# A change to a kernel

A Trainium2 kernel in raw Bass. Each change is traced through the code before it is run; then its result is given, and at the end why.

## The inputs

The reference program's inputs, by name, type and shape:

~~~text
x: float32 [32, 256, 256]
ctx_1024: float32 [32, 77, 256]
mask_1xSxS2_ff0: float32 [1, 256, 77]
g_xattn: float32 [2]
g_ffn: float32 [2]
L0_xattn_kernel_q: float32 [1, 1, 256, 256]
L0_xattn_kernel_k: float32 [1, 1, 256, 256]
L0_xattn_kernel_v: float32 [1, 1, 256, 256]
L0_xattn_bias_q: float32 [256]
L0_xattn_bias_k: float32 [256]
L0_xattn_bias_v: float32 [256]
L0_ffn_k0: bool [512, 1024]
L0_ffn_k1: bool [1024, 1024]
L0_ffn_k2: bool [1024, 256]
L0_ffn_s0: float32 []
L0_ffn_s1: float32 []
L0_ffn_s2: float32 []
L1_xattn_Wq: float32 [256, 256]
L1_xattn_Wkv: float32 [32, 256]
L1_xattn_Wc: float32 [256, 256]
L1_ffn_gate_w: float32 [256, 64]
L1_ffn_shared_gate_w: float32 [256, 1]
L1_ffn_shared_gate_up_w: float32 [256, 1024]
L1_ffn_shared_down_w: float32 [512, 256]
L1_ffn_expert_gate_up_w: float32 [64, 256, 256]
L1_ffn_expert_down_w: float32 [64, 128, 256]
~~~

## The kernel

This version passes the check below. Parts that the changes do not touch are left out, as marked.

~~~python
from contextlib import ExitStack
import numpy as np
import concourse.bass as bass
from concourse import mybir
F32 = mybir.dt.float32
F16 = mybir.dt.float16
BF16 = mybir.dt.bfloat16
I32 = mybir.dt.int32
U32 = mybir.dt.uint32
U8 = mybir.dt.uint8
ALU = mybir.AluOpType
ACT = mybir.ActivationFunctionType
AX = mybir.AxisListType.X
P = 128
NB, S, D = 32, 256, 256
S2 = 77
T2, C2 = S // P, D // P
F = 1024
FK = F // P
# ... lines 20 to 25 stand in the diff
NT = NB * S
XR = D + E
TW = XR + 1
# ... lines 29 to 35 stand in the diff
PARTS = [(k, h, h * S2 - k * P) for k in range(PC) for h in range(HC) if -S2 < h * S2 - k * P < P]
def parts_of(k):
    mine = [i for i, part in enumerate(PARTS) if part[0] == k]
    return slice(mine[0], mine[-1] + 1), PARTS[mine[0]][1], PARTS[mine[-1]][1]
# ... lines 40 to 45 left out
        self.sem, self.per = sem, per
    def nth(self, j, b):
        return b * self.per + j + 1
class Steps:
    def __init__(self, eng, sem, per):
        self.eng, self.sem, self.per = eng, sem, per
    def start(self, b):
        self.base, self.k = b * self.per, 0
# ... lines 54 to 57 left out
    def wait(self):
        self.eng.wait_ge(self.sem, self.base + self.k)
    def end(self):
        assert self.k == self.per, (self.k, self.per)
def build(nc, x, ctxT, maskT, g_xattn, g_ffn, wq0, wk0, wv0, bq0, bk0, bv0, k0, k1, k2, s0, s1, s2,
          wqT1, wkvT1, wcT1, gates_w, sgu_w, sdown_w, e_wts, out, table):
    es = ExitStack()
    with es:
        def sb(name, shape, dt=F32):
            return es.enter_context(nc.sbuf_tensor(name, shape, dt))
        def sem(name):
            return es.enter_context(nc.semaphore(name))
# ... lines 70 to 74 left out
        ps_lg = es.enter_context(nc.psum_tensor("ps_lg", [P, 2, 512], F32))
        ps_pt0 = es.enter_context(nc.psum_tensor("ps_pt0", [P, 512], F32))
        ps_m = es.enter_context(nc.psum_tensor("ps_m", [P, 512], F32))
        ps_tr = es.enter_context(nc.psum_tensor("ps_tr", [P, 512], F32))
        ps_yo = es.enter_context(nc.psum_tensor("ps_yo", [P, 512], F32))
        ps_pt = [ps_pt0, ps_yo]
        ps_turned = [ps_tr] * 5
        ps_eg = [ps_tr, ps_m]
        ps_row, ps_carried = ps_pt0, ps_yo
        def turned(k):
            return ps_pt[k % 2][:, 0:len(TURNED[k % 2]) * P].rearrange("p (c n) -> p c n", n=P)
        def two(ap):
            return ap[:, :].rearrange("p (a n) -> p a n", a=2)
# ... lines 88 to 99 stand in the diff
        spare = sb("spare", [P, 2])
        sc = sb("sc", [P, 16])
        G0X, F0, G1X, G1F = (sc[:, i:i + 1] for i in range(4))
        raw = sb("raw", [P, 7])
# ... lines 104 to 116 left out
        wb0, wb1, wb2 = (held[:, i:j].bitcast(F16).rearrange("p (c n) -> p c n", c=c)
                         for i, j, c in zip(places[4:7], places[5:8], (C2, FK, FK)))
        assert 8 * EW <= places[4] and 16 * EW <= places[7]
        wq_h, wq_l = sb("wq_h", [P, C2, D], F16), sb("wq_l", [P, C2, D], F16)
        wk_h, wk_l = sb("wk_h", [P, C2, D], F16), sb("wk_l", [P, C2, D], F16)
        VN = D + DH
        wv_h, wv_l = sb("wv_h", [P, C2, VN], F16), sb("wv_l", [P, C2, VN], F16)
        wkr_h, wkr_l = sb("wkr_h", [P, C2, P], F16), sb("wkr_l", [P, C2, P], F16)
        wp_h, wp_l = sb("wp_h", [P, C2, D], F16), sb("wp_l", [P, C2, D], F16)
        wc_h, wc_l = sb("wc_h", [P, C2, D], F16), sb("wc_l", [P, C2, D], F16)
# ... lines 127 to 131 left out
        mT = sb("mT", [S2, S])
        x0 = sb("x0", [P, T2, D])
        ctx = sb("ctx", [P, C2, S2])
        ctx_h, ctx_l = sb("ctx_h", [P, C2, P], F16), sb("ctx_l", [P, C2, P], F16)
        xn = [sb(f"xn{i}", [P, T2, D]) for i in range(3)]
        xt_h = [sb(f"xt{i}_h", [P, C2, S], F16) for i in range(4)]
        xt_l = [sb(f"xt{i}_l", [P, C2, S], F16) for i in range(4)]
# ... lines 139 to 143 left out
        q32 = sb("q32", [P, C2, S])
# ... lines 145 to 148 left out
        kr32 = sb("kr32", [P, S2])
        s32 = sb("s32", [S2, S])
        l32 = sb("l32", [S2, S])
        o32 = sb("o32", [P, T2, D])
        x1 = sb("x1", [P, T2, D])
        x1_kept = sb("x1_kept", [P, T2, D])
        h0_h, h0_l = sb("h0_h", [P, FK, S], F16), sb("h0_l", [P, FK, S], F16)
        h1_h, h1_l = sb("h1_h", [P, FK, S], F16), sb("h1_l", [P, FK, S], F16)
# ... lines 157 to 170 stand in the diff
        vb = sb("vb", [P, len(PARTS), 2, VW], F16)
        rmax = [sb(f"rmax{i}", [P, HC]) for i in range(2)]
        p32 = sb("p32", [P, PC * P])
        pt_h, pt_l = sb("pt_h", [P, PC, P], F16), sb("pt_l", [P, PC, P], F16)
        rden = sb("rden", [P, HC])
        att = sb("att", [P, T2, D])
        at_h, at_l = sb("at_h", [P, C2, S], F16), sb("at_l", [P, C2, S], F16)
# ... lines 178 to 180 left out
        th = sb("th", [P, IS // P, S])
        ga = sb("ga", [P, 4, S])
        ac = sb("ac", [P, SK, S])
        ac_h, ac_l = sb("ac_h", [P, SK, S], F16), sb("ac_l", [P, SK, S], F16)
# ... lines 185 to 191 left out
        chosen = sb("chosen", [P, T2, E], F16)
# ... lines 193 to 216 left out
        consts2 = sem("consts2")
# ... lines 218 to 232 left out
        q_rdy, q_ev, s_rdy, s_ev, l_ok = sem("q_rdy"), sem("q_ev"), sem("s_rdy"), sem("s_ev"), sem("l_ok")
        sv_rdy, sv_ev, x1_ok = sem("sv_rdy"), sem("sv_ev"), sem("x1_ok")
        l0_rdy, l0_hi, l0_lo = (many(n, FK // 2) for n in ("l0_rdy", "l0_hi", "l0_lo"))
# ... lines 236 to 242 stand in the diff
        cnt_rdy, mrow_ok, vc_ok = sem("cnt_rdy"), sem("mrow_ok"), sem("vc_ok")
        lg_rdy, z_ok, p_ok = (many(n, 4) for n in ("lg_rdy", "z_ok", "p_ok"))
        pt_rdy, pt_hi_ok, pt_lo_ok = (many(n, 8) for n in ("pt_rdy", "pt_hi_ok", "pt_lo_ok"))
# ... lines 246 to 269 left out
        def on(b):
            return not isinstance(b, int) or 0 <= b < NB
# ... lines 272 to 302 left out
        def _(sp):
            def load_split(k):
                src, dst = splits[k][:2]
                sp.dma_start(dst, src).then_inc(split_in[k], 16)
# ... lines 307 to 310 left out
            def load_x(b):
                w(sp, x1_ok, b)
                sp.dma_start(x0[:, :, :], x[bass.ds(b, 1)].rearrange("o (t p) d -> p (o t) d", p=P)).then_inc(x_in, 16)
            def load_ctx(b):
                w(sp, ctx_split, b)
                sp.dma_start(ctx[:, :, :], ctxT[bass.ds(b, 1)].rearrange("o (c p) k -> p (o c) k", p=P)).then_inc(ctx_in, 16)
            def pass_rows(b):
                sp.wait_ge(ch_ok, b + 1)
                sp.wait_ge(ln_nm[3], 2 * b + 2)
                if written(b)[0] is xs:
                    w(sp, scattered, 16 * T2 * TOPK * b)
                sp.dma_start(written(b)[0][:, :, 0:XR], xr[:, :, :]).then_inc(xr_out, 16)
            def store_x4(b):
                sp.wait_ge(x4_ok, b + 1)
                sp.dma_start(out[bass.ds(b * S, S)].rearrange("(t p) n -> p t n", p=P), x4[:, :, :]).then_inc(x4_out, 16)
# ... lines 326 to 331 left out
            for dst, src in small:
                sp.dma_start(dst, src.partition_broadcast(P)).then_inc(small_dma, 16)
            sp.dma_start(bqk[:, 0, :], bq0).then_inc(small_dma, 16)
            sp.dma_start(bqk[:, 1, :], bk0).then_inc(small_dma, 16)
            sp.dma_start(mT[:, :], maskT).then_inc(small_dma, 16)
            for k in range(3):
# ... lines 338 to 344 stand in the diff
                sp.dma_start(table[es.start * CAP:es.stop * CAP].rearrange("(e c) n -> c e n", c=CAP),
                             xg[1][:, :].unsqueeze(1).to_broadcast([P, len(es), TW])).then_inc(table_dma, 16)
            sp.wait_ge(bools_ok, 1)
            load_split(9)
            sp.wait_ge(bools_ok, 2)
# ... lines 350 to 362 left out
            with sp.Fori(3, NB - 2) as n:
# ... lines 364 to 367 left out
            def load_weights(e, u):
                w(sp, e_dn, e - XD + 1)
                sp.dma_start(ew[u][:, :, :], e_wts[bass.ds(e, 1)].rearrange("o p k n -> p (o k) n")).then_inc(e_w[u], 16)
            def load_held(i):
                sp.dma_start(held[:, i * EW:(i + 1) * EW].rearrange("p (k n) -> p k n", k=3), e_wts[i * XD + XD - 1]).then_inc(
                    held_w[i // 8], 16)
            sp.wait_ge(setup_lo, 10)
            sp.wait_ge(setup_hi, 10)
            sp.wait_ge(bools_ok, 3)
# ... lines 377 to 384 left out
            sp.wait_ge(l2_rdy, NB)
# ... lines 386 to 390 left out
            def load_rows(e, u):
                w(sp, e_wt, e - XD + 1)
                w(sp, e_aid, e - XD + 1)
                w(sp, e_same, e - XD + 1)
                sp.dma_start(xg[u][:, :], table[bass.ds(e * CAP, CAP)]).then_inc(e_x[u], 16)
# ... lines 396 to 400 left out
            sp.wait_ge(scattered, 16 * T2 * TOPK * NB)
            for e in range(XD):
                load_rows(e, e)
            each_expert(sp, load_expert, XD)
            for par in range(2):
                sp.wait_ge(e_out[par], outs(E - 2 + par, par))
        @block.gpsimd
        def _(pool):
# ... lines 409 to 415 stand in the diff
            g.affine_select(out=ident[:, :], in_=ident[:, :], compare_op=ALU.not_equal, fill=1.0,
# ... lines 417 to 435 stand in the diff
                   allow_small_or_imprecise_dtypes=True).then_inc(consts2, 1)
            g.iota(tokf[:, :], pattern=[[P, T2]], base=-S, channel_multiplier=1,
                   allow_small_or_imprecise_dtypes=True).then_inc(consts2, 1)
            g.iota(spare[:, :], pattern=[[CAP, 2]], base=NT + CAP, channel_multiplier=1,
                   allow_small_or_imprecise_dtypes=True).then_inc(consts2, 1)
            g.memset(ones16[:, :], 1.0).then_inc(consts2, 1)
            g.memset(pad_in[:, :], 0.0).then_inc(consts2, 1)
            g.memset(minushalf[:, :], -0.5).then_inc(consts2, 1)
            g.memset(carry[:, :], 0.0).then_inc(consts2, 1)
            g.memset(ctx_h[:, :, :], 0.0).then_inc(consts2, 1)
            g.memset(ctx_l[:, :, :], 0.0).then_inc(consts2, 1)
            for rows in xg:
                g.memset(rows[:, 0:XR], 0.0).then_inc(consts2, 1)
            g.memset(xg[1][:, XR:TW], float(NT)).then_inc(consts2, 1)
# ... lines 450 to 456 stand in the diff
                pool.wait_ge(ctx_in, 16 * b + 16)
                w(pool, v_rdy, b)
                w(pool, cx_ok, 2 * b)
# ... lines 460 to 462 left out
                g.tensor_tensor(ctx_l[:, :, 0:S2], ctx[:, :, :], ctx_h[:, :, 0:S2], ALU.subtract).then_inc(ctx_split, 1)
            def take_ctx(b):
# ... lines 465 to 467 left out
                g.tensor_copy(cx_h[:, :, :], ctx_h[:, :, 0:S2]).then_inc(cx_ok, 1)
                g.tensor_copy(cx_l[:, :, :], ctx_l[:, :, 0:S2]).then_inc(cx_ok, 1)
            def take_keys(b):
                pool.wait_ge(kp_ev, b + 1)
                pool.wait_ge(vp_ev, b + 1)
                w(pool, lg_rdy.sem, lg_rdy.nth(3, b - 1))
                w(pool, vc_ok, b)
                plain(1)
                g.tensor_copy(vpc[:, :], vp32[:, :]).then_inc(kr_hi, 1)
# ... lines 477 to 486 stand in the diff
                if group == "a":
                    pool.wait_ge(slots_ok, b + 1)
                    pool.wait_ge(tok_ok, b + 1)
# ... lines 490 to 498 left out
                rows, slots = written(b)
                for i in GROUPS[group]:
                    t, k = divmod(i, TOPK)
                    g.indirect_dma_start(
                        out=table, out_offset=bass.IndirectOffsetOnAxis(ap=slots[:, t, k:k + 1], axis=0),
                        in_=rows[:, t, :], in_offset=None, bounds_check=NT - 1, oob_is_err=False,
# ... lines 505 to 511 left out
            def ln_coef(i, b):
                pool.wait_ge(ln_st[i], b + 1)
                g.tensor_tensor(rs[i][:, :], nt[i][:, 0, :], minushalf[:, :], ALU.pow).then_inc(ln_root[i], 1)
                if i == 0:
                    pool.wait_ge(ln_root[i], b + 1)
                    g.tensor_tensor(nb[i][:, :], nt[i][:, 1, :], rs[i][:, :], ALU.mult).then_inc(ln_cf[i], 1)
            def ln_norm(b):
# ... lines 519 to 522 left out
                for t in range(T2):
                    last = g.tensor_scalar(xn[0][:, t, :], x0[:, t, :], rs[0][:, t:t + 1], nb[0][:, t:t + 1], ALU.mult, ALU.add)
                last.then_inc(ln_nm[0], 1)
# ... lines 526 to 577 left out
            def add_out(e, u):
# ... lines 579 to 582 left out
                g.indirect_dma_start(
                    out=out, out_offset=bass.IndirectOffsetOnAxis(ap=aid[u][:, 0:1], axis=0),
                    in_=ey[u][:, :], in_offset=None, bounds_check=NT + 3 * CAP - 1, oob_is_err=False,
                    compute_op=ALU.add).then_inc(e_out[u % 2], 16)
# ... lines 587 to 590 left out
        def _(act):
            a = nc.scalar
            def split_high(ks):
                for k in ks:
                    src, landed, hi, lo = splits[k]
                    act.wait_ge(split_in[k], 16)
                    if hi is None:
                        for h in range(HC):
                            last = a.activation(wkr_h[:, :, h * DH:(h + 1) * DH], landed, ACT.Copy, scale=WS)
                        last.then_inc(setup_hi, 1)
                    else:
                        a.activation(hi, landed, ACT.Copy, scale=WS).then_inc(setup_hi, 1)
# ... lines 603 to 609 stand in the diff
                    w(act, xr_out, 16 * b)
                for t in range(T2):
                    a.activation(dst[:, t, 0:D], src[:, t, :], ACT.Identity, bias=nb[i][:, t:t + 1],
                                 scale=rs[i][:, t:t + 1]).then_inc(ln_nm[i], 1)
# ... lines 614 to 616 left out
            def a_kv(b):
                act.wait_ge(kv_rdy, b + 1)
                w(act, s_rdy, b)
                w(act, handoff, b)
                for c in range(C2):
                    a.activation(kp32[:, c, :], ps_lg[:, 0, c * P:c * P + S2], ACT.Relu, bias=bqk[:, 1, c:c + 1], scale=1 / WS)
                a.activation(kr32[:, :], ps_lg[:, 0, 2 * P:2 * P + S2], ACT.Copy, scale=1 / (WS * float(np.sqrt(DH)))).then_inc(kp_ev, 1)
# ... lines 624 to 628 left out
            def a_q(b):
                act.wait_ge(q_rdy, b + 1)
                for c in range(C2):
                    ins = a.activation(q32[:, c, :], ps_lg[:, 1, c * S:(c + 1) * S], ACT.Relu, bias=bqk[:, 0, c:c + 1], scale=1 / WS)
                ins.then_inc(q_ev, 1)
            def a_s(b):
                act.wait_ge(s_rdy, b + 1)
                w(act, l_ok, b)
                a.activation(s32[:, :], ps_lg[0:S2, 0, 0:S], ACT.Relu, scale=1 / 16.0).then_inc(s_ev, 1)
            def a_sv(b):
                act.wait_ge(sv_rdy, b + 1)
                w(act, x1_ok, b)
                a.activation(o32[:, :, :], ps_lg[:, 1, :].rearrange("p (t n) -> p t n", t=T2), ACT.Relu).then_inc(sv_ev, 1)
            def b_l0(j, b):
                if j == 0:
                    w(act, l1_rdy.sem, l1_rdy.nth(3, b - 1))
                act.wait_ge(l0_rdy.sem, l0_rdy.nth(j, b))
                a.activation(h0_h[:, 2 * j:2 * j + 2, :], two(bank[j % 2]), ACT.Relu).then_inc(l0_hi.sem, 1)
            def b_l1(j, b):
                act.wait_ge(l1_rdy.sem, l1_rdy.nth(j, b))
                w(act, l2_rdy, b)
                a.activation(h1_h[:, 2 * j:2 * j + 2, :], two(bank[j % 2]), ACT.Relu).then_inc(l1_hi.sem, 1)
            def c_qp(b):
                act.wait_ge(qp_rdy, b + 1)
                a.activation(qp_h[:, :, :], two(ps_m), ACT.Copy, scale=1 / WS).then_inc(qp_hi, 1)
# ... lines 654 to 666 left out
            def c_vb(b):
                act.wait_ge(vb_rdy, b + 1)
                a.activation(vb[:, :, :, :].rearrange("p s a n -> p (s a n)"), ps_tr[:, 0:len(PARTS) * 2 * VW], ACT.Copy).then_inc(vb_ok, 1)
# ... lines 670 to 677 left out
            def d_gu(j, b):
                act.wait_ge(gu_rdy.sem, gu_rdy.nth(j, b))
                w(act, gu_ac.sem, gu_ac.nth(j, b - 1))
                a.activation(th[:, j, :], bank[j % 2][:, 0:S], ACT.Tanh, scale=0.5 / WS).then_inc(gu_th.sem, 1)
# ... lines 682 to 794 left out
            def weighted(e, u):
# ... lines 796 to 798 left out
                a.activation(ey0[u % 2][:, :], ps_lg[:, u % 2, 0:D], ACT.Copy, scale=ewt[u][:, 0:1]).then_inc(e_y0, 1)
# ... lines 800 to 820 left out
        def _(pe):
            mm = nc.tensor.matmul
# ... lines 823 to 866 left out
            def a_q(b):
                w(pe, p_ok.sem, p_ok.nth(3, b - 2))
                pe.wait_ge(tr_lo[0], b + 1)
                feature_major(ps_lg[:, 1, :].rearrange("p (a n) -> p a n", a=2), wq_h, wq_l, xt_h[0], xt_l[0]).then_inc(q_rdy, 1)
# ... lines 871 to 882 left out
            def b_l0(j, b):
                if j == 0:
                    pe.wait_ge(tr_lo[1], b + 1)
                    w(pe, gu_ac.sem, gu_ac.nth(2, b - 2))
                elif j == 1:
                    w(pe, gu_ac.sem, gu_ac.nth(3, b - 2))
                else:
                    pe.wait_ge(l0_lo.sem, l0_lo.nth(j - 2, b))
                for m in (2 * j, 2 * j + 1):
                    for k, (s_, m_) in enumerate([(wb0[:, c, m * P:(m + 1) * P], xp[:, c, :]) for xp in (xt_h[1], xt_l[1]) for c in range(C2)]):
                        ins = mm(two(bank[j % 2])[:, m % 2, :], s_, m_, start=(k == 0), stop=(k == 3))
                ins.then_inc(l0_rdy.sem, 1)
            def b_l1(m, b):
                j = m // 2
                if m % 2 == 0:
                    if j < 2:
                        pe.wait_ge(l0_lo.sem, l0_lo.nth(j + 2, b))
                        pe.wait_ge(l0_lo.sem, l0_lo.nth(3, b))
                    else:
                        pe.wait_ge(l1_lo.sem, l1_lo.nth(j - 2, b))
                for i, hp in enumerate((h0_h, h0_l)):
                    for k in range(FK):
                        ins = mm(two(bank[j % 2])[:, m % 2, :], wb1[:, k, m * P:(m + 1) * P], hp[:, k, :],
                                 start=(i == 0 and k == 0), stop=(i == 1 and k == FK - 1))
                if m % 2:
                    ins.then_inc(l1_rdy.sem, 1)
            def b_l2(t, b):
# ... lines 910 to 912 left out
                for k in range(FK):
                    if t == 0 and k == FK - 2:
                        pe.wait_ge(l1_lo.sem, l1_lo.nth(3, b))
                    for i, hp in enumerate((h1_h, h1_l)):
                        ins = mm(two(ps_yo)[:, t, :], hp[:, k, t * P:(t + 1) * P], wb2[:, k, :],
# ... lines 918 to 924 left out
            def c_am(b):
                pe.wait_ge(qp_lo, b + 1)
                pe.wait_ge(cx_ok, 2 * b + 2)
                for t in range(T2):
                    tt = slice(t * P, (t + 1) * P)
                    ins = three(ps_tr[:, t * S2:(t + 1) * S2],
                                [(qp_h[:, c, tt], qp_l[:, c, tt], cx_h[:, c, :], cx_l[:, c, :]) for c in range(C2)])
                ins.then_inc(am_rdy, 1)
            def c_cnt(b):
                pe.wait_ge(hot_ok, b + 1)
                for t in range(T2):
                    mm(ps_tr[:, 2 * P:2 * P + S2], ones16[:, :], hot[:, t, :], start=(t == 0), stop=(t == T2 - 1))
                for t in range(T2):
                    ins = mm(ps_tr[0:S2, 3 * P:3 * P + 1], hot[:, t, :], ones16[:, 0:1], start=(t == 0), stop=(t == T2 - 1))
                ins.then_inc(cnt_rdy, 1)
            def c_lg(r, b):
                t, c = divmod(r, C2)
                if r == 0:
# ... lines 943 to 956 stand in the diff
                    pe.wait_ge(p_ok.sem, p_ok.nth(k // 2, b))
                if k >= 2:
                    pe.wait_ge(pt_lo_ok.sem, pt_lo_ok.nth(k - 2, b))
# ... lines 960 to 963 left out
                for j, block in enumerate(TURNED[k % 2]):
                    ins = nc.tensor.transpose(turned(k)[:, j, :], p32[:, block * P:(block + 1) * P], ident[:, :])
                ins.then_inc(pt_rdy.sem, 1)
            def c_vb(b):
                pe.wait_ge(vc_ok, b + 1)
                for i, (k, h, at) in enumerate(PARTS):
                    ins = mm(ps_tr[:, i * 2 * VW:(i + 1) * 2 * VW], wide[:, P - at:2 * P - at], vc2[:, :, :].rearrange("p a n -> p (a n)"),
                             start=True, stop=True)
                ins.then_inc(vb_rdy, 1)
            def c_av(r, b):
# ... lines 974 to 979 left out
                for k in range(PC):
                    mine, h0, h1 = parts_of(k)
                    for half, pt in enumerate((pt_h, pt_h, pt_l)):
# ... lines 983 to 992 left out
            def token_major(dst, xh, xl, wh, wl, kk):
                for t in range(T2):
                    tt = slice(t * P, (t + 1) * P)
# ... lines 996 to 1035 left out
            def d_dn(t, b):
                w(pe, x2_ok, b + 2 if not isinstance(b, int) else min(b + 2, NB))
                tt = slice(t * P, (t + 1) * P)
                for k in range(SK):
                    if t == 0:
                        pe.wait_ge(ac_lo.sem, ac_lo.nth(k, b))
                    ins = three(two(ps_yo)[:, t, :], [(ac_h[:, k, tt], ac_l[:, k, tt], dn_h[:, k, :], dn_l[:, k, :])],
# ... lines 1043 to 1045 left out
            def first(n):
                m, c, d = n + 1, n - 1, n - 2
                if on(n):
                    b_l0(0, n)
                if on(c):
                    c_qp(c)
                if on(n):
                    b_l0(1, n)
                    b_l0(2, n)
# ... lines 1055 to 1057 left out
                    d_dn(0, d)
                if on(n):
                    b_l0(3, n)
                if on(c):
# ... lines 1062 to 1072 stand in the diff
                    c_lg(1, c)
                    c_pt(1, c)
                if on(n):
                    b_l1(2, n)
# ... lines 1077 to 1083 left out
                if on(n):
                    b_l1(3, n)
# ... lines 1086 to 1092 left out
                if on(n):
                    b_l1(4, n)
                if on(c):
                    c_av(2, c)
                if on(n):
                    b_l1(5, n)
# ... lines 1099 to 1142 left out
            def last_batch(b):
# ... lines 1144 to 1149 left out
                d_gu(1, b)
                d_cp(b)
                d_gu(2, b)
# ... lines 1153 to 1159 stand in the diff
            body(0)
            pe.wait_ge(setup_lo, 10)
            body(1)
# ... lines 1163 to 1178 left out
            def ids_across(e, u):
                if within(e, -1) and isinstance(e, int):
                    w(pe, e_same, e - 1)
                mm(ps_row[:, 0:CAP], xg[u][:, XR:TW].to_broadcast([P, P]), ident[:, :], start=True, stop=True).then_inc(e_row, 1)
# ... lines 1183 to 1194 left out
            def down(e, u):
                pe.wait_ge(e_ac, e + 1)
                w(pe, e_y0, e - 1)
                mm(ps_lg[:, u % 2, 0:D], eac[u % 2][:, :], ew[u][:, 2, :], start=True, stop=True).then_inc(e_dn, 1)
            def carried(e, u):
                pe.wait_ge(e_same, e + 1 if within(e, 1) else e)
                pe.wait_ge(e_y, e)
                mm(ps_carried[:, 0:D], same[u % 2][:, :], ey[(u - 1) % XD][:, :], start=True, stop=True).then_inc(e_cr, 1)
# ... lines 1203 to 1217 left out
        def _(dve):
# ... lines 1219 to 1224 left out
            def split_low(ks):
                for k in ks:
                    src, landed, hi, lo = splits[k]
                    dve.wait_ge(setup_hi, k + 1)
                    if hi is None:
                        for h in range(HC):
                            hs = slice(h * DH, (h + 1) * DH)
                            last = v.scalar_tensor_tensor(wkr_l[:, :, hs], landed, WS, wkr_h[:, :, hs], ALU.mult, ALU.subtract)
                        last.then_inc(setup_lo, 1)
                    else:
                        v.scalar_tensor_tensor(lo, landed, WS, hi, ALU.mult, ALU.subtract).then_inc(setup_lo, 1)
# ... lines 1236 to 1271 left out
            def ln_sums(i, b, src, made, each=1):
# ... lines 1273 to 1275 left out
                for t in range(T2):
                    last = v.bn_stats(stats[i][:, t, :], src[:, t, :])
                ln_chain[i].did(last)
            def ln_moments(i):
# ... lines 1280 to 1282 left out
                for t in range(T2):
                    last = v.bn_aggr(mv[i][:, t, :], stats[i][:, t, :])
# ... lines 1285 to 1287 left out
                v.tensor_scalar(nt[i][:, 0, :], mv[i][:, :, 1], EPS, None, ALU.add).then_inc(ln_st[i], 1)
                ch.end()
            def ln_shift(i, b):
                dve.wait_ge(ln_root[i], b + 1)
                v.tensor_tensor(nb[i][:, :], nt[i][:, 1, :], rs[i][:, :], ALU.mult).then_inc(ln_cf[i], 1)
# ... lines 1293 to 1295 left out
            def tr_low(i, b, lo, hi):
                dve.wait_ge(tr_hi[i], b + 1)
                v.tensor_tensor(lo[:, :, :], two(ps_turned[i]), hi[:, :, :], ALU.subtract).then_inc(tr_lo[i], 1)
            def a_v(b):
                dve.wait_ge(v_rdy, b + 1)
                w(dve, vr_ev, b)
                v.scalar_tensor_tensor(v32[:, :], ps_pt0[0:S2, 0:D], 1 / WS, bv[0:S2, :], ALU.mult, ALU.add).then_inc(v_ev, 1)
            def a_l(b):
                dve.wait_ge(s_ev, b + 1)
                w(dve, sv_rdy, b)
                v.tensor_tensor(l32[:, :], s32[:, :], mT[:, :], ALU.add).then_inc(l_ok, 1)
            def a_x1(b):
# ... lines 1308 to 1310 left out
                v.scalar_tensor_tensor(x1[:, :, :], o32[:, :, :], G0X, x0[:, :, :], ALU.mult, ALU.add).then_inc(x1_ok, 1)
            def b_lo(hi, lo, hh, hl, j, b):
                dve.wait_ge(hi.sem, hi.nth(j, b))
                v.scalar_tensor_tensor(hl[:, 2 * j:2 * j + 2, :], two(bank[j % 2]), 0.0, hh[:, 2 * j:2 * j + 2, :],
                                       ALU.max, ALU.subtract).then_inc(lo.sem, 1)
            def b_l0(j, b):
                b_lo(l0_hi, l0_lo, h0_h, h0_l, j, b)
            def b_l1(j, b):
                b_lo(l1_hi, l1_lo, h1_h, h1_l, j, b)
            def b_x2(b):
                dve.wait_ge(l2_rdy, b + 1)
                dve.wait_ge(x1_copied, b + 1)
                w(dve, x3_ok, b)
                w(dve, ln_nm[2], 2 * b)
                v.scalar_tensor_tensor(x2[:, :, :], two(ps_yo), F0, x1_kept[:, :, :], ALU.mult, ALU.add).then_inc(x2_ok, 1)
# ... lines 1326 to 1331 stand in the diff
                plain(1)
                for t in range(T2):
                    last = v.max(am8[:, t, :], ps_tr[:, t * S2:(t + 1) * S2])
                cch.did(last)
                cch.wait()
                plain(2)
                for t in range(T2):
                    last = v.max_index(ami[:, t, :], am8[:, t, :], ps_tr[:, t * S2:(t + 1) * S2])
                cch.did(last)
                cch.wait()
                cch.did(v.tensor_copy(amf[:, :], ami[:, :, 0]))
                cch.wait()
                for t in range(T2):
                    last = v.tensor_scalar(hot[:, t, :], iota_k[:, :], amf[:, t:t + 1], None, ALU.is_equal)
# ... lines 1346 to 1353 stand in the diff
                v.tensor_copy(vc2[:, 0, DH:VW], cnt[:, :])
                dve.wait_ge(handoff, b + 1)
                cch.did(v.tensor_scalar(vc[:, :], vpc[:, :], cnt[:, 0:1], None, ALU.mult))
# ... lines 1357 to 1359 left out
                v.tensor_tensor(vc2[:, 1, 0:DH], vc[:, :], vc2[:, 0, 0:DH], ALU.subtract).then_inc(vc_ok, 1)
                cch.end()
            def c_max(r, b):
                dve.wait_ge(lg_rdy.sem, lg_rdy.nth(r, b))
                lg = ps_lg[:, :, 0:HB * S2].rearrange("p g (h k) -> p g h k", k=S2)
# ... lines 1365 to 1369 left out
            def c_pt(k, b):
                dve.wait_ge(pt_hi_ok.sem, pt_hi_ok.nth(k, b))
                cc = slice(TURNED[k % 2].start, TURNED[k % 2].stop)
                v.tensor_tensor(pt_l[:, cc, :], turned(k), pt_h[:, cc, :], ALU.subtract).then_inc(pt_lo_ok.sem, 1)
            def c_norm(r, b):
                t, c = divmod(r, C2)
                dve.wait_ge(av_rdy.sem, av_rdy.nth(r, b))
                av = ps_m[:, 0:HC * VW].rearrange("p (h n) -> p h n", n=VW)
                v.reciprocal(rden[:, :], av[:, :, DH]).then_inc(av_dve, 1)
                dve.wait_ge(av_dve, 5 * b + r + 2)
                v.tensor_tensor(att[:, t, c * P:(c + 1) * P].rearrange("p (h n) -> p h n", n=DH), av[:, :, 0:DH],
                                rden[:, :].unsqueeze(2).to_broadcast([P, HC, DH]), ALU.mult).then_inc(av_ev.sem, 1)
            def c_x3(b):
                dve.wait_ge(wc_rdy, b + 1)
                w(dve, x4_ok, b)
                v.scalar_tensor_tensor(x3[:, :, :], two(ps_m), G1X, x2[:, :, :], ALU.mult, ALU.add).then_inc(x3_ok, 1)
            def d_max(b):
                dve.wait_ge(rt_rdy, b + 1)
                plain(3)
                for t in range(T2):
                    last = v.max(lt8[:, t, :], ps_pt0[:, t * (E + 1):t * (E + 1) + E])
                last.then_inc(lt_ok, 1)
                dve.wait_ge(lt_ok, b + 1)
                v.tensor_scalar(ltm[:, :], lt8[:, :, 0], -1 / WS, None, ALU.mult).then_inc(rt_max, 1)
            def d_choose(b):
# ... lines 1395 to 1397 left out
                for t in range(T2):
                    last = v.max(e8[:, t, :], ex[:, t, :])
# ... lines 1400 to 1402 left out
                for t in range(T2):
                    last = v.match_replace(erp[:, t, :], e8[:, t, :], ex[:, t, :], -1.0)
# ... lines 1405 to 1411 left out
                for t in range(T2):
                    last = v.scalar_tensor_tensor(xr[:, t, D:XR], ex[:, t, :], er8[:, t:t + 1], chosen[:, t, :], ALU.mult, ALU.mult)
                last.then_inc(ch_ok, 1)
            def d_pos(b):
# ... lines 1416 to 1419 left out
                v.tensor_tensor(carry[:, :], ps_tr[:, T2 * E:(T2 + 1) * E], carry[:, :], ALU.add).then_inc(pos_ev, 1)
            def d_slots(b):
                rows, slots = written(b)
# ... lines 1423 to 1430 left out
                for t in range(T2):
                    last = v.max(v8[:, t, :], val[:, t, :])
# ... lines 1433 to 1435 left out
                v.tensor_copy(rows[:, :, XR], tokf[:, :]).then_inc(tok_ok, 1)
                v.tensor_scalar(slots[:, :, :], v8[:, :, :], -1.0, float(NT), ALU.mult, ALU.add).then_inc(slots_ok, 1)
                rch.end()
            def d_gu(j, b):
                dve.wait_ge(gu_th.sem, gu_th.nth(j, b))
                two_ = two(bank[j % 2])
                v.scalar_tensor_tensor(ga[:, j, :], th[:, j, :], 1.0, two_[:, 0, :], ALU.add, ALU.mult).then_inc(gu_dve, 1)
                dve.wait_ge(gu_dve, 4 * b + j + 1)
                v.scalar_tensor_tensor(ac[:, j, :], ga[:, j, :], 0.5 / (WS * WS), two_[:, 1, :], ALU.mult, ALU.mult).then_inc(gu_ac.sem, 1)
            def d_ac(j, b):
                dve.wait_ge(ac_hi.sem, ac_hi.nth(j, b))
                v.tensor_tensor(ac_l[:, j, :], ac[:, j, :], ac_h[:, j, :], ALU.subtract).then_inc(ac_lo.sem, 1)
            def d_x4(b):
# ... lines 1449 to 1451 left out
                v.tensor_scalar(sgc[:, :], sgt[:, :], 1.0, G1F, ALU.add, ALU.mult).then_inc(sg_ok, 1)
                dve.wait_ge(sg_ok, b + 1)
                for t in range(T2):
                    last = v.scalar_tensor_tensor(x4[:, t, :], two(ps_yo)[:, t, :], sgc[:, t:t + 1], x3[:, t, :], ALU.mult, ALU.add)
                last.then_inc(x4_ok, 1)
            def first(n):
# ... lines 1458 to 1464 left out
                if on(n):
                    b_l0(0, n)
# ... lines 1467 to 1471 left out
                if on(n):
                    b_l0(1, n)
                if on(c):
# ... lines 1475 to 1484 stand in the diff
                    c_max(0, c)
                if on(m) and on(n):
                    ln_first(m)
# ... lines 1488 to 1500 left out
                if on(n):
                    b_l1(0, n)
# ... lines 1503 to 1562 left out
            def last_batch(b):
# ... lines 1564 to 1576 left out
                d_ac(0, b)
                d_ac(1, b)
                d_gu(2, b)
                d_gu(3, b)
# ... lines 1581 to 1592 stand in the diff
            body(0)
            split_low(FOR_D)
            body(1)
            body(2)
# ... lines 1597 to 1601 left out
            def match(e, u):
                dve.wait_ge(e_row, e)
                w(dve, e_cr, e - 2)
                v.tensor_scalar(same[u % 2][:, :], ps_row[:, 0:CAP], xg[(u - 1) % XD][:, XR:TW], None, ALU.is_equal).then_inc(e_same, 1)
            def weight(e, u):
                dve.wait_ge(e_tr, e + 1)
                v.tensor_scalar(ewt[u][:, :], xg[u][:, bass.ds(D + e, 1)], sc[:, 7:8], None, ALU.mult).then_inc(e_wt, 1)
            def targets(e, u):
# ... lines 1610 to 1614 left out
                v.tensor_scalar(aid[u][:, :], moved[u % 2][:, :], spare[:, u % 2:u % 2 + 1], xg[u][:, XR:TW], ALU.mult, ALU.max).then_inc(e_aid, 1)
            def summed(e, u):
# ... lines 1617 to 1619 left out
                if within(e, -1):
                    dve.wait_ge(e_cr, e)
                    v.tensor_tensor(ey[u][:, :], ey0[u % 2][:, :], ps_carried[:, 0:D], ALU.add).then_inc(e_y, 1)
                else:
                    v.tensor_copy(ey[u][:, :], ey0[u % 2][:, :]).then_inc(e_y, 1)
            def expert(e, u):
# ... lines 1626 to 1632 left out
                v.scalar_tensor_tensor(ega[u % 2][:, :], eth[u % 2][:, :], 1.0, bank[u % 2][:, 0:P], ALU.add, ALU.mult).then_inc(e_ga, 1)
                dve.wait_ge(e_ga, e + 1)
                v.scalar_tensor_tensor(eac[u % 2][:, :], ega[u % 2][:, :], 0.5, bank[u % 2][:, P:2 * P], ALU.mult, ALU.mult).then_inc(e_ac, 1)
# ... lines 1636 to 1672 left out
~~~

## The check

Each version is built for the chip and then run in the instruction-level simulator with its race detector on. The run must end, and the outputs must be finite and agree with the reference within bounds. A version can fail by a data race, a semaphore race, a deadlock, NaN or inf, wrong values, a read of memory that it has not written, or a refusal by the build. The simulator fills memory that was never written with NaN and refuses most reads of bytes that still belong to an earlier tile.

## Change 1, to the kernel above

~~~diff
--- before.py
+++ after.py
@@ -20,6 +20,9 @@
 H, DH = 16, 16
 HC = P // DH
 HB = HC // 2
+PH = 2
+HP = HC // PH
+Q4 = P // 4
 VW = DH + 1
 E, IE, IS, CAP, TOPK = 64, 128, 512, 128, 8
 SK = IS // P
@@ -29,7 +32,7 @@
 EPS = 1e-5
 WS = 64.0
 HS = 1.0 / 32
-NEG = -1e30
+FAR = 61440.0
 XD = 4
 PC = -(-HC * S2 // P)
 TURNED = [range(0, 3), range(3, PC)]
@@ -88,12 +91,12 @@
         ident = sb("ident", [P, P])
         ones16 = sb("ones16", [P, P], F16)
         before16 = sb("before16", [P, P], F16)
-        row0 = sb("row0", [P, P], BF16)
         iota_k = sb("iota_k", [P, S2])
         wide = sb("wide", [S2, 3 * P], F16)
         ebase = sb("ebase", [P, E])
         headmask = sb("headmask", [P, HC])
         halfmask = sb("halfmask", [P, HB])
+        pairmask = sb("pairmask", [P, PH])
         pad_in = sb("pad_in", [P, 1])
         minushalf = sb("minushalf", [P, T2])
         tokf = sb("tokf", [P, T2])
@@ -157,14 +160,14 @@
         x2 = sb("x2", [P, T2, D])
         cx_h, cx_l = sb("cx_h", [P, C2, S2], F16), sb("cx_l", [P, C2, S2], F16)
         kr_h, kr_l = sb("kr_h", [P, S2], F16), sb("kr_l", [P, S2], F16)
-        kb_h, kb_l = sb("kb_h", [P, HB, S2], F16), sb("kb_l", [P, HB, S2], F16)
+        kst = sb("kst", [P, PH, S2], F16)
+        qst = sb("qst", [P, C2, HP, S], F16)
         vpc = sb("vpc", [S2, DH])
         qp_h, qp_l = sb("qp_h", [P, C2, S], F16), sb("qp_l", [P, C2, S], F16)
         am8 = sb("am8", [P, T2, 8])
         ami = sb("ami", [P, T2, 8], U32)
         amf = sb("amf", [P, T2])
         hot = sb("hot", [P, T2, S2], F16)
-        mrow = sb("mrow", [P, HB, S2], BF16)
         cnt = sb("cnt", [S2, 1])
         vc = sb("vc", [S2, DH])
         vc2 = sb("vc2", [S2, 2, VW], F16)
@@ -236,7 +239,7 @@
         l1_rdy, l1_hi, l1_lo = (many(n, FK // 2) for n in ("l1_rdy", "l1_hi", "l1_lo"))
         l2_rdy, x2_ok = sem("l2_rdy"), sem("x2_ok")
         lt_ok, sg_ok = sem("lt_ok"), sem("sg_ok")
-        cx_ok, kr_hi = sem("cx_ok"), sem("kr_hi")
+        cx_ok, kr_hi, qst_ok = sem("cx_ok"), sem("kr_hi"), sem("qst_ok")
         handoff, kb_ok, ctx_hi = sem("handoff"), sem("kb_ok"), sem("ctx_hi")
         qp_rdy, qp_hi, qp_lo = sem("qp_rdy"), sem("qp_hi"), sem("qp_lo")
         am_rdy, hot_ok, c_dve = sem("am_rdy"), sem("hot_ok"), sem("c_dve")
@@ -338,7 +341,7 @@
                 load_bools(k)
             for k in FOR_C:
                 load_split(k)
-            sp.wait_ge(consts2, 31)
+            sp.wait_ge(consts2, 29)
             for k in range(3):
                 sp.dma_start(out[NT + k * CAP:NT + (k + 1) * CAP], xg[0][:, 0:D]).then_inc(table_dma, 16)
             def clear_table(es):
@@ -409,7 +412,6 @@
             g = nc.gpsimd
             g.memset(ident[:, :], 0.0).then_inc(consts2, 1)
             g.memset(before16[:, :], 1.0).then_inc(consts2, 1)
-            g.memset(row0[:, :], 0.0).then_inc(consts2, 1)
             g.memset(headmask[:, :], 1.0).then_inc(consts2, 1)
             g.memset(wide[:, :], 0.0).then_inc(consts2, 1)
             pool.wait_ge(consts2, 5)
@@ -417,19 +419,17 @@
                             base=0, pattern=[[-1, P]], channel_multiplier=1).then_inc(consts2, 1)
             g.affine_select(out=before16[:, :], in_=before16[:, :], compare_op=ALU.is_gt, fill=0.0,
                             base=0, pattern=[[1, P]], channel_multiplier=-1).then_inc(consts2, 1)
-            g.affine_select(out=row0[:, :], in_=row0[:, :], compare_op=ALU.not_equal, fill=1.0,
-                            base=0, pattern=[[0, P]], channel_multiplier=1).then_inc(consts2, 1)
             g.affine_select(out=headmask[:, :], in_=headmask[:, :], compare_op=ALU.is_ge, fill=0.0,
                             base=0, pattern=[[-DH, HC]], channel_multiplier=1).then_inc(consts2, 1)
             g.affine_select(out=wide[:, :], in_=wide[:, :], compare_op=ALU.not_equal, fill=1.0,
                             base=P, pattern=[[-1, 3 * P]], channel_multiplier=1).then_inc(consts2, 1)
-            pool.wait_ge(consts2, 10)
+            pool.wait_ge(consts2, 8)
             g.affine_select(out=headmask[:, :], in_=headmask[:, :], compare_op=ALU.is_gt, fill=0.0,
                             base=DH, pattern=[[DH, HC]], channel_multiplier=-1).then_inc(consts2, 1)
-            g.affine_select(out=row0[:, :], in_=row0[:, :], compare_op=ALU.not_equal, fill=1.0,
-                            base=-P // 2, pattern=[[0, P]], channel_multiplier=1).then_inc(consts2, 1)
-            pool.wait_ge(consts2, 12)
+            pool.wait_ge(consts2, 9)
             g.tensor_tensor(halfmask[:, :], headmask[:, 0:HB], headmask[:, HB:HC], ALU.add).then_inc(consts2, 1)
+            pool.wait_ge(consts2, 10)
+            g.tensor_tensor(pairmask[:, :], halfmask[:, 0:PH], halfmask[:, PH:HB], ALU.add).then_inc(consts2, 1)
             g.iota(iota_k[:, :], pattern=[[1, S2]], base=0, channel_multiplier=0,
                    allow_small_or_imprecise_dtypes=True).then_inc(consts2, 1)
             g.iota(ebase[:, :], pattern=[[-CAP, E]], base=NT, channel_multiplier=0,
@@ -450,7 +450,7 @@
             g.memset(vc2[:, :, :], 0.0).then_inc(consts2, 1)
             g.memset(p32[:, HC * S2:PC * P], 0.0).then_inc(consts2, 1)
             g.memset(pool_pad[:, :], 0.0).then_inc(consts2, 1)
-            pool.wait_ge(consts2, 31)
+            pool.wait_ge(consts2, 29)
             def plain(site):
                 return g.tensor_tensor(pool_pad[:, site:site + 1], pad_in[:, :], pad_in[:, :], ALU.mult)
             def split_ctx(b):
@@ -477,10 +477,12 @@
                 g.tensor_copy(kr_h[:, :], kr32[:, :]).then_inc(kr_hi, 1)
                 pool.wait_ge(kr_hi, 2 * b + 2)
                 g.tensor_tensor(kr_l[:, :], kr32[:, :], kr_h[:, :], ALU.subtract).then_inc(handoff, 1)
-                hm = halfmask[:, :].unsqueeze(2).to_broadcast([P, HB, S2])
                 pool.wait_ge(handoff, b + 1)
-                g.tensor_tensor(kb_h[:, :, :], kr_h[:, :].unsqueeze(1).to_broadcast([P, HB, S2]), hm, ALU.mult).then_inc(kb_ok, 1)
-                g.tensor_tensor(kb_l[:, :, :], kr_l[:, :].unsqueeze(1).to_broadcast([P, HB, S2]), hm, ALU.mult).then_inc(kb_ok, 1)
+                for rows, part in ((slice(0, 2 * Q4), kr_h), (slice(2 * Q4, 3 * Q4), kr_l)):
+                    n = rows.stop - rows.start
+                    g.tensor_tensor(kst[rows, :, :], part[rows, :].unsqueeze(1).to_broadcast([n, PH, S2]),
+                                    pairmask[rows, :].unsqueeze(2).to_broadcast([n, PH, S2]), ALU.mult).then_inc(kb_ok, 1)
+                    pool.wait_ge(kb_ok, 2 * b + (1 if part is kr_h else 2))
             GROUPS = {"a": range(0, 2), "b": range(2, 3), "c": range(3, 4), "d": range(4, 6), "e": range(6, 7), "f": range(7, 8),
                       "g": range(8, 9), "h": range(9, 10), "i": range(10, 12), "j": range(12, 14), "k": range(14, T2 * TOPK)}
             def scatter(b, group):
@@ -603,7 +605,7 @@
             split_high(FOR_A)
             act.wait_ge(small_dma, 16 * 9)
             a.activation(tg[:, :], raw[:, 0:4], ACT.Tanh).then_inc(gates_tanh, 1)
-            act.wait_ge(consts2, 31)
+            act.wait_ge(consts2, 29)
             def ln_norm(i, b, src, dst):
                 act.wait_ge(ln_cf[i], b + 1)
                 if i == 3:
@@ -943,14 +945,13 @@
                     pe.wait_ge(sv_ev, b + 2 if not isinstance(b, int) else min(b + 2, NB))
                     pe.wait_ge(kb_ok, 2 * b + 2)
                     pe.wait_ge(mrow_ok, b + 1)
+                    pe.wait_ge(qst_ok, b + 1)
                 else:
                     pe.wait_ge(p_ok.sem, p_ok.nth(r - 1, b))
                 tt = slice(t * P, (t + 1) * P)
-                for i, (keys, queries) in enumerate([(mrow, None), (kb_h, qp_h), (kb_l, qp_h), (kb_h, qp_l)]):
-                    for g_ in range(2):
-                        rows = slice(g_ * 64, (g_ + 1) * 64)
-                        ins = mm(ps_lg[:, g_, 0:HB * S2], row0[rows, :] if queries is None else queries[rows, c, tt], keys[rows, :, :],
-                                 start=(i == 0), stop=(i == 3))
+                for p in range(HP):
+                    g_, at = divmod(p, HP // 2)
+                    ins = mm(ps_lg[:, g_, at * PH * S2:(at + 1) * PH * S2], qst[:, c, p, tt], kst[:, :, :], start=True, stop=True)
                 ins.then_inc(lg_rdy.sem, 1)
             def c_pt(k, b):
                 if k % 2 == 0:
@@ -1062,11 +1063,12 @@
                     c_cnt(c)
                 if on(d):
                     d_dn(1, d)
+                if on(n):
+                    b_l1(0, n)
                 if on(c):
                     c_lg(0, c)
                     c_vb(c)
                 if on(n):
-                    b_l1(0, n)
                     b_l1(1, n)
                 if on(c):
                     c_pt(0, c)
@@ -1153,7 +1155,7 @@
                 d_gu(3, b)
                 d_dn(0, b)
                 d_dn(1, b)
-            pe.wait_ge(consts2, 31)
+            pe.wait_ge(consts2, 29)
             pe.wait_ge(setup_lo, 5)
             body(-1)
             pe.wait_ge(bools_ok, 3)
@@ -1326,6 +1328,14 @@
             def c_qp(b):
                 dve.wait_ge(qp_hi, b + 1)
                 v.scalar_tensor_tensor(qp_l[:, :, :], two(ps_m), 1 / WS, qp_h[:, :, :], ALU.mult, ALU.subtract).then_inc(qp_lo, 1)
+            def c_stack(b):
+                dve.wait_ge(qp_lo, b + 1)
+                for p in range(HP):
+                    mine = slice(p * Q4, (p + 1) * Q4)
+                    v.tensor_copy(qst[Q4:2 * Q4, :, p, :], qp_l[mine, :, :])
+                    v.tensor_copy(qst[0:Q4, :, p, :], qp_h[mine, :, :])
+                    last = v.tensor_copy(qst[2 * Q4:3 * Q4, :, p, :], qp_h[mine, :, :])
+                last.then_inc(qst_ok, 1)
             def c_argmax(b):
                 dve.wait_ge(am_rdy, b + 1)
                 cch.start(b)
@@ -1346,8 +1356,9 @@
                 last.then_inc(hot_ok, 1)
             def c_counts(b):
                 dve.wait_ge(cnt_rdy, b + 1)
-                v.tensor_scalar(mrow[:, :, :], ps_tr[:, 2 * P:2 * P + S2].unsqueeze(1).to_broadcast([P, HB, S2]),
-                                0.0, NEG, ALU.is_equal, ALU.mult).then_inc(mrow_ok, 1)
+                far = slice(3 * Q4, P)
+                v.tensor_scalar(kst[far, :, :], ps_tr[far, 2 * P:2 * P + S2].unsqueeze(1).to_broadcast([Q4, PH, S2]),
+                                0.0, -FAR, ALU.is_equal, ALU.mult).then_inc(mrow_ok, 1)
                 cch.did(v.tensor_copy(cnt[:, :], ps_tr[0:S2, 3 * P:3 * P + 1]))
                 cch.wait()
                 w(dve, vb_rdy, b)
@@ -1475,10 +1486,11 @@
                     c_argmax(c)
                 if on(n):
                     b_l0(2, n)
+                if on(n):
+                    b_l0(3, n)
                 if on(c):
                     c_counts(c)
-                if on(n):
-                    b_l0(3, n)
+                    c_stack(c)
                 if on(d):
                     d_x4(d)
                 if on(c):
@@ -1581,12 +1593,13 @@
                 d_ac(2, b)
                 d_ac(3, b)
                 d_x4(b)
+            v.memset(qst[3 * Q4:P, :, :, :], FAR)
             ln_first(0)
             split_low(FOR_A)
             fold_gates()
             from_bools(0)
             from_bools(1)
-            dve.wait_ge(consts2, 31)
+            dve.wait_ge(consts2, 29)
             body(-1)
             from_bools(2)
             split_low(FOR_C)
~~~

### Trace

1. Hunks, in order.
 - Constants: `PH = 2`, `HP = HC // PH` = 4, `Q4` = 32; `NEG` becomes `FAR = 61440.0`.
 - SBUF: `row0`, `kb_h`, `kb_l`, `mrow` go; `pairmask` [128,2], `kst` [128,2,77] F16 and `qst` [128,2,4,256] F16 arrive.
 - Semaphores: `qst_ok` is new.
 - SP, Act, PE, DVE and Pool: the final `consts2` wait goes from 31 to 29.
 - Pool setup: the `row0` memset and its two selects go, a `pairmask` add arrives, inner waits become 8, 9, 10.
 - Pool `take_keys`: writes `kst` rows 0-63 and 64-95, one `kb_ok` each.
 - PE `c_lg`: waits for `qst_ok`, then four matmuls into `ps_lg`.
 - PE `first`: `b_l1(0, n)` moves before `c_lg(0, c)`.
 - DVE: `c_stack` is new, `c_counts` writes `kst` rows 96-127, `b_l0(3, n)` moves before `c_counts`, and a `qst` memset stands before `ln_first(0)`.

2. Space. Per partition `qst` adds 2·4·256·2 = 4096 B, `kst` 308 B, `pairmask` 8 B. Removed are `kb_h` and `kb_l` at 616 B each, `mrow` 616 B and `row0` 256 B. Net growth is about 2.3 KB. The total cannot be formed, since allocations are left out.

3. Total of `consts2`. Before the change, Pool counts as follows: five memsets (5), five selects (10), two selects (12), `halfmask` (13), `iota_k` 14, `ebase` 15, `tokf` 16, `spare` 17, `ones16` 18, `pad_in` 19, `minushalf` 20, `carry` 21, `ctx_h` 22, `ctx_l` 23, four `xg` rows (27), `xg[1]` tail 28, `vc2` 29, `p32` 30, `pool_pad` 31. This equals the old 31 exactly, so the printed Pool instructions account for every increment. After the change: minus three, plus one, is 29. The final waits agree.

4. Inner waits, walked in new order. Pool issues `g.memset(ident...)` to 1, `g.memset(before16...)` to 2, `g.memset(headmask...)` to 3, `g.memset(wide...)` to 4. The next line, unchanged context in the hunk, is `pool.wait_ge(consts2, 5)`. Does anything stand between the memsets and this wait, or does another engine supply the fifth? The hunk covers old lines 409 to 415 without a gap, and line 416 is the `ident` select. Every other increment of `consts2` belongs to a Pool instruction after this wait, and step 3 leaves no spare increment on another engine: one more would make the old total 32 rather than the 31 that all engines wait for. The value therefore stays at 4, and Pool waits for 5.

5. Cross-check with the waits further on. `pool.wait_ge(consts2, 8)` follows four memsets plus four selects, 8. `9` follows the second `headmask` select. `10` follows `halfmask`, before `pairmask` reads it. The 8 and the 9 were renumbered for the missing `row0` instructions and the 10 came with `pairmask`, while the first kept 5 against 4. In the old code the first wait matched five memsets exactly. The mismatch is real.

6. Consequences. Pool never gets past its first wait. SP stops at `sp.wait_ge(consts2, 29)`, Act at `act.wait_ge(consts2, 29)`, PE at `pe.wait_ge(consts2, 29)`, and DVE at or before its own 29. No printed branch avoids the wait; it is straight-line setup and is reached on every schedule.

7. Stacked product, assuming setup ran. `c_stack` puts `qp_h` of group p in rows 0-31, `qp_l` in 32-63, `qp_h` in 64-95. `kst` has `kr_h` in rows 0-63 and `kr_l` in 64-95. The products are h·h, l·h and h·l. Is `kr_h[32:64]` the same key as `kr_h[0:32]`? `wkr_h` is filled per head with the same `landed`, so the rows repeat each 16. `pairmask` keeps head parity: `halfmask` columns 0+2 and 1+3 give even and odd heads. Group p holds heads 2p and 2p+1, which land at `at*154` of bank `g_`: p=0 gives bank 0 offset 0, p=1 bank 0 offset 154, p=3 bank 1 offset 154. The end is 308, within 512 columns. The values close.

8. Mask. `FAR` is 15·4096, exact in F16. Rows 96-127 contribute 32·61440·(−61440), about −1.2e11, in fp32 where a count is zero, and 0 elsewhere. It is finite and far below any logit.

9. `start=True` on every matmul, two per bank. The Trainium skill's PSUM page says this clears the bank's bits, not its data. Each group is a single matmul on disjoint columns, so nothing is lost.

10. Legality. Partition starts are 0, 32, 64, 96, and the 64-row Pool operands start at 0. Pool touches only SBUF here. In `c_counts`, `ps_tr` is the sole tensor input. The shifted copies in `c_stack` have one input each, so the hazard of two SBUF inputs in different quadrants does not arise.

11. Hazards on `qst` and `kst`. Is the far memset ordered before PE reads? It precedes `c_stack` on DVE, whose last copy increments `qst_ok`; the VectorE page says the next op starts after the pipeline empties, and the later DVE waits on dependent results separate the two widely. Does `c_stack(b)` overwrite `qst` under `c_lg(3, b-1)`? It waits for `qp_lo` b+1, which depends on `qp_rdy` from PE after those matmuls in program order. `kst` rows 0-95 wait for `lg_rdy.nth(3, b - 1)`, and rows 96-127 wait for `cnt_rdy`, likewise later on PE.

12. Moved calls. PE `b_l1(0, n)` needs `l0_lo.nth(3, n)`; DVE now runs `b_l0(3, n)` before `c_counts`, and PE issues `b_l0(3, n)` and `c_cnt` earlier. No cycle appears in the printed lines.

13. Weighing. The data path, mask and reordering hold up as far as printed. The setup wait for 5 has only four earlier increments, and the rest sit behind it on the same queue. This is certain and precedes any computed output, so the forecast is a deadlock on `consts2` with Pool stuck at 4.

Verdict before the run: it deadlocks (chance of passing: 3 in 100).

### Result

The version deadlocked.

~~~text
DeadlockException: Deadlock detected!
simulate(): machine quiescent with 5 timeline(s) still parked — deadlock:
  Core 0: PL waits for an instruction of its own.
  The program has branches, so an instruction said to be still to come may never run.
  Core 0: PL is stuck at I-337 (RegisterMove, just before kernel.py:418): consts2 (Sem100) is 4 and must be >= 5. PL I-335 (TensorScalarAffineSelect, kernel.py:418) would add 1, but comes 2 instructions after this wait, on the same engine; 24 more instructions would add to it.
  Core 0: PE is stuck at I-2318 (EventSemaphore, just before kernel.py:851): consts2 (Sem100) is 4 and must be >= 29. PL I-335 (TensorScalarAffineSelect, kernel.py:418) would add 1, but comes 2 instructions after I-337, where PL is stuck; 24 more instructions would add to it.
  Core 0: SP is stuck at I-75 (DMACopy, kernel.py:346): consts2 (Sem100) is 4 and must be >= 29. PL I-335 (TensorScalarAffineSelect, kernel.py:418) would add 1, but comes 2 instructions after I-337, where PL is stuck; 24 more instructions would add to it.
  Core 0: DVE is stuck at I-5654 (EventSemaphore, just before kernel.py:1300): consts2 (Sem100) is 4 and must be >= 29. PL I-335 (TensorScalarAffineSelect, kernel.py:418) would add 1, but comes 2 instructions after I-337, where PL is stuck; 24 more instructions would add to it.
  ... the rest is left out
~~~

## Trying a fix

Steps 4 and 5 found this fault: the message has PL stuck just before kernel.py:418 with consts2 at 4 against 5, and the 29 that PE, SP and DVE wait for lies behind it. The wait has to ask for 4, the count of memsets left.

~~~diff
--- before.py
+++ after.py
@@ -415,5 +415,5 @@
             g.memset(headmask[:, :], 1.0).then_inc(consts2, 1)
             g.memset(wide[:, :], 0.0).then_inc(consts2, 1)
-            pool.wait_ge(consts2, 5)
+            pool.wait_ge(consts2, 4)
             g.affine_select(out=ident[:, :], in_=ident[:, :], compare_op=ALU.not_equal, fill=1.0,
                             base=0, pattern=[[-1, P]], channel_multiplier=1).then_inc(consts2, 1)
~~~

Four memsets reach 4, so Pool goes on, and the later waits of 8, 9, 10 and 29 match the recount. What the deadlock hid is untested: the unwaited qst memset ahead of the PE reads, the order of kst writes against reads, the moved b_l0 and b_l1 calls, and fp16 accuracy of the stacked product. The far memset is covered only through later DVE increments, which is the main risk. Chance of passing: 77 in 100.

The patched version failed with a data race.

~~~text
RaceCondition: Serialization hazard (Pool instruction with Q7 core 4 reading SBUF partitions 64-79 then Pool instruction with Q7 core 0 reading SBUF partitions 64-79): the earlier instruction completes at semaphore $220 >= 256 and engine Pool has only waited for $220 >= 0 when the current instruction issues; two Q7 cores both reading, or both writing, the same 16 SBUF partitions at the same time can corrupt data and hang the Pool engine (seen on trn2 hardware). Make the Pool engine wait for the earlier instruction's completion before it issues the current one.
Earlier instruction:
[cut]
~~~

### A second try, on top of the first

The first fault is gone: the deadlock has given way to a race that it hid. Pool cores are counted from the operand's start partition, so core 4 of a full-height instruction and core 0 of one starting at 64 both read rows 64-79. The only printed batch instruction of Pool starting at 64 is the change's second kst product, `slice(2 * Q4, 3 * Q4)`. The earlier one completes at $220 >= 256; its listing is cut. As 16·T2·TOPK = 256, it is likely the last scatter of batch 0, which the kb_ok wait does not cover. A repair can keep each core on its own rows. Waiting for the scatter would tie take_keys to it. Instead, kr_l goes to rows 0-95 first, then kr_h over 0-63: both start at 0, and the kb_ok wait orders the overwrite.

~~~diff
--- before.py
+++ after.py
@@ -479,9 +479,9 @@
                 g.tensor_tensor(kr_l[:, :], kr32[:, :], kr_h[:, :], ALU.subtract).then_inc(handoff, 1)
                 pool.wait_ge(handoff, b + 1)
-                for rows, part in ((slice(0, 2 * Q4), kr_h), (slice(2 * Q4, 3 * Q4), kr_l)):
+                for rows, part in ((slice(0, 3 * Q4), kr_l), (slice(0, 2 * Q4), kr_h)):
                     n = rows.stop - rows.start
                     g.tensor_tensor(kst[rows, :, :], part[rows, :].unsqueeze(1).to_broadcast([n, PH, S2]),
                                     pairmask[rows, :].unsqueeze(2).to_broadcast([n, PH, S2]), ALU.mult).then_inc(kb_ok, 1)
-                    pool.wait_ge(kb_ok, 2 * b + (1 if part is kr_h else 2))
+                    pool.wait_ge(kb_ok, 2 * b + (1 if part is kr_l else 2))
             GROUPS = {"a": range(0, 2), "b": range(2, 3), "c": range(3, 4), "d": range(4, 6), "e": range(6, 7), "f": range(7, 8),
                       "g": range(8, 9), "h": range(9, 10), "i": range(10, 12), "j": range(12, 14), "k": range(14, T2 * TOPK)}
~~~

Both products now start at partition 0, so core k stays on rows 16k to 16k+15 as in other Pool work. The final rows are unchanged: kr_h in 0-63, kr_l in 64-95. kb_ok still rises by two, PE waits for both, and the first wait guards the overwrite. Rows 96-127 stay with DVE. The remaining risk is a further race or an accuracy miss in the stacked product that the early stop hid. Chance of passing: 82 in 100.

The patched version passed the check.

The run confirms that the wait for 4 and the reordered `kst` products together pass; the patched version was not run on a chip. The two patches together cure both faults and add no wait. They give up only that `kst` rows 0-63 are written twice, first with `kr_l` products that are then overwritten. That the earlier instruction was the last scatter of batch 0 was a guess from left-out lines and stays unproven.

## Why change 1 failed

Two rules decide the case. First, a wait cannot be met by increments queued behind it on its own engine; this comes from the code and the first message. The `row0` memset protected the old wait as one of its five increments. A chip would hang too (not run), since the hang page lists an unsatisfiable semaphore wait as a cause of hangs and the GpSimd queue is strict FIFO.

Second, in a Pool compute instruction the Q7 cores are counted from the start partition of the operand, and two cores must not both read, or both write, the same 16 partitions at once. The second `kst` product started at row 64, so core 0 took rows that core 4 takes in an instruction starting at 0. The wait on `kb_ok` covered the first product but not the earlier instruction that the race message names. Before the change the `kb_h` and `kb_l` products started at partition 0, so each core kept to its own rows. Writing `kr_l` over rows 0-95 and then `kr_h` over rows 0-63 restores that.

The trace in hindsight. Steps 3 to 5 decided the deadlock. The second fault was missed in step 10, which accepts the partition starts and notes that the 64-row Pool operands start at 0, but does not ask which Q7 cores serve the 32-row operand at 64. Step 13 therefore called the rest sound too early. Step 11 rests the far `qst` memset partly on the pipeline flush; the VectorE page adds that a next op that is not held starts earlier and that the flush is no visibility fence, so that reason is thin, and its order between `c_lg(3, b-1)` and the next `c_qp` leans on left-out PE lines. Step 12 also has left-out neighbours. The patched version keeps both places and passed, which clears them under the check and not as arguments.

To carry over. When an instruction that increments a shared setup semaphore is removed, recount every wait on that semaphore, including intermediate waits that the diff shows only as unchanged context. Count for each the increments that can arrive before it, not just the final total. When a Pool operand is cut to a partition range that does not start at 0, ask which Q7 core serves each 16 rows and what else of Pool may still be on them.
